# A change to a kernel

A Trainium2 kernel in raw Bass. Each change is traced through the code before it is run; then its result is given, and at the end why.

## The inputs

From the reference program:

~~~python
kernel_name = 'mk_gps_d1_gnn_r16_05cc9f'
~~~

The reference program's inputs, by name, type and shape:

~~~text
x: float32 [625, 1024]
src: int32 [20625]
dst: int32 [20625]
L0_gnn_W: float32 [1024, 1024]
L0_gnn_a: float32 [1, 2048]
L0_mix_w_qkv: float32 [3072, 1024]
L0_mix_w_out: float32 [1024, 1024]
L0_mix_b_out: float32 [1024]
L0_ffn_router_w: float32 [8, 1024]
L0_ffn_rg: float32 [8, 1024, 4096]
L0_ffn_ru: float32 [8, 1024, 4096]
L0_ffn_rd: float32 [8, 4096, 1024]
L0_ffn_sg: float32 [1024, 8192]
L0_ffn_su: float32 [1024, 8192]
L0_ffn_sd: float32 [8192, 1024]
~~~

## The kernel

This version passes the check below. Parts that the changes do not touch are left out, as marked.

~~~python
from contextlib import ExitStack
import numpy as np
import concourse.bass as bass
from concourse import mybir
F32 = mybir.dt.float32
F32R = mybir.dt.float32r
BF16 = mybir.dt.bfloat16
F16 = mybir.dt.float16
I32 = mybir.dt.int32
U32 = mybir.dt.uint32
ALU = mybir.AluOpType
ACT = mybir.ActivationFunctionType
# ... lines 13 to 15 left out
TP = 125
NT = N // TP
D = 1024
KT = D // P
HALF = 512
E = 8
CAP = int(1.25 * N / E)
GROWS = 112
# ... lines 24 to 34 left out
HEADS = 16
HD = 64
PAIRS = HEADS // 2
# ... lines 38 to 41 left out
Q = 4
U = 30
TOGETHER = 2
RING = 10
RAW = 3
BLK = 15
STEPS = E * Q
USED0 = RING + 1
ONE = 1
A0, X0, R0 = 0, 2, 6
T_BANK = (A0 + 1, A0)
TB = (5, 6, 7)
GW = 256
G_K, G_V, G_Q, G_OUT = 4, 8, 12, 16
ACT_CHUNKS = (3, 5, 7, 9, 12, 14, 16, 18, 21, 23, 25, 27)
SLOTS = 7
DVE_ONEHOTS = 2 * EG - len(ACT_CHUNKS)
# ... lines 59 to 65 stand in the diff
Q_PARTS = ((0, 1), (2,), (3,), ())
Q_BANK = (7, 2, 0, 3, 4, 1)
ATT_BANK = ((4, 1, 7), (2, 0, 3))
class Order:
    def __init__(self, s, gate, sd, rd, a_bank, s_bank):
        self.s, self.gate, self.sd, self.rd = s, gate, sd, rd
        self.a_bank = a_bank
        self.s_bank = s_bank
# ... lines 74 to 77 left out
    def shared(self, u):
        return self.s <= u < self.s + 4
    def source(self, u):
        def rows(half):
            return lambda t: t[:, half * 1024:(half + 1) * 1024]
        def columns(j):
            return lambda t: t[:].rearrange("p (k n) -> p k n", k=KT)[:, :, j * P:(j + 1) * P]
        if self.shared(u):
            return (self.s + (u - self.s) % 2 * 2) // 2, columns((u - self.s) // 2)
        return u // 2, rows(u % 2)
    def view(self, t, u):
        return t[:].rearrange("p (k n) -> p k n", k=KT) if self.shared(u) else t[:]
# ... lines 90 to 95 stand in the diff
    sems = {}
    def sem(name):
        if name not in sems:
            sems[name] = ctx.enter_context(nc.semaphore(name))
        return sems[name]
    cursor = [16512]
    def place(name, shape, dt, at=None):
        size = int(np.prod(shape[1:])) * mybir.dt.size(dt)
        size = (size + 31) // 32 * 32
        off = cursor[0] if at is None else at
        if at is None:
            cursor[0] += size
        return nc.alloc_sbuf_tensor_at(name, shape, dt, offset=off)
# ... lines 109 to 111 left out
    ident = place("ident", [P, P], F32)
# ... lines 113 to 125 left out
    c_hi = [place(f"c_hi{s}", [P, 1024], F32R) for s in range(RING)]
    c_lo = [place(f"c_lo{s}", [P, 1024], F32R) for s in range(RING)]
# ... lines 128 to 172 left out
    for i in range(2):
        buf_at.append(here())
        wT_hi.append(place(f"wT_hi{i}", [P, KT, GW], F32R))
        wT_lo.append(place(f"wT_lo{i}", [P, KT, GW], F32R))
    h_at = here()
    vv = place("vv", [TP, NT, PAIRS, VW], F32)
    h = place("h", [TP, NT, D], F32, at=h_at)
# ... lines 180 to 185 stand in the diff
    y = place("y", [TP, NT, D], F32, at=k_at)
    scr = place("scr", [TP, D], F32, at=k_at)
    tail_at = here()
    zt = [place(f"zt{i}", [TP, N], F32) for i in range(2)]
    KV = place("KV", [P, PAIRS, VW], F32)
    gscr = [place(f"gscr{i}", [TP, HALF], F32, at=tail_at + i * 2048) for i in range(2)]
    dn = place("dn", [TP, PAIRS, 2], F32, at=tail_at + 2 * 2048)
# ... lines 193 to 200 left out
    rr = {n: place("rr_" + n, [TP, 8], F32) for n in
# ... lines 202 to 226 left out
    S = place("S", [TP, NT, E, CAP], BF16, at=conv_at + 4 * 4096)
# ... lines 228 to 235 left out
    lgT = place("lgT", [2 * E, NP2], F32)
# ... lines 237 to 242 left out
    PS = [ctx.enter_context(nc.psum_tensor(f"ps{b}", [P, HALF], F32)) for b in range(8)]
    y_rows = nc.dram_tensor("y_rows", [N, D], F32).ap()
# ... lines 245 to 247 left out
    y_rows_t = y_rows.rearrange("(t p) d -> t p d", p=TP)
# ... lines 249 to 253 left out
    sd_v = sd.rearrange("(i k p) n -> i p k n", k=2, p=P)
# ... lines 255 to 280 left out
    def _(sp):
        sp.dma_start(src_i[:, 0:EC], src.rearrange("(p c) -> p c", p=TP)).then_inc(sem("src_in"), 16)
        sp.dma_start(dst_i[:, 0:EC], dst.rearrange("(p c) -> p c", p=TP)).then_inc(sem("dst_in"), 16)
        for t in range(NT):
            sp.dma_start(resid[:, t, :], x_t[t]).then_inc(sem("x_in"), 16)
        for n, v in enumerate(loads):
            if n in (2, 3):
                sp.wait_ge(sem("w_lo"), 2 * (n - 1))
            elif n >= 4:
# ... lines 290 to 313 stand in the diff
            step(E - 1, q, LAST if q == Q - 1 else STEP)
        for t in range(NT):
            sp.wait_ge(sem("sd_added"), count(E - 1, Q - 1, 2 * NT, 2 * t + 2 + ONE))
            sp.dma_start(out_t[t], resid[:, t, :]).then_inc(sem("out_stored"), 16)
        sp.wait_ge(sem("out_stored"), 16 * NT)
    @block.gpsimd
    def _(pool):
        chain = [0]
        def link(ins):
            chain[0] += 1
            ins.then_inc(sem("pool_chain"), 1)
            pool.wait_ge(sem("pool_chain"), chain[0])
# ... lines 326 to 336 left out
        link(nc.gpsimd.affine_select(out=ident[:], in_=ones[:], pattern=[[-1, P]], compare_op=ALU.is_equal,
                                     fill=0.0, base=0, channel_multiplier=1))
        link(nc.gpsimd.memset(ones_b[:], 1.0))
        link(nc.gpsimd.affine_select(out=tri[:], in_=ones_b[:], pattern=[[1, P]], compare_op=ALU.is_gt,
                                     fill=0.0, base=0, channel_multiplier=-1))
# ... lines 342 to 353 left out
        with pool.Fori(0, NG) as gr:
            pool.wait_ge(sem("digits"), gr * 2 + 2)
            nc.gpsimd.tensor_tensor(Ci[:, :, :, 0], Ci[:, :, :, 0], v_lo[:], ALU.add).then_inc(sem("counted"), 1)
            nc.gpsimd.tensor_tensor(Ci[:, :, :, 1], Ci[:, :, :, 1], v_int[:], ALU.add).then_inc(sem("counted"), 1)
        pool.wait_ge(sem("rwT_ps"), 1)
        pool.dma_start(b_bc[:], b_out.partition_broadcast(TP)).then_inc(sem("b_in"), 16)
        pool.wait_ge(sem("b_in"), 16)
        pool.wait_ge(sem("xn_done"), NT)
        for t in range(NT):
# ... lines 363 to 369 stand in the diff
        def gather():
            nc.gpsimd.indirect_dma_start(
                out=xg[:], out_offset=None, in_=y_rows,
                in_offset=bass.IndirectOffsetOnAxis(ap=tok_cur[:, 0:1], axis=0)).then_inc(sem("xg_in"), 16)
        link(nc.gpsimd.tensor_copy(tok_cur[0:CAP, :], tok_u[:, 0:1]))
        gather()
        def turn_over(e):
            pool.wait_ge(sem("rd_added"), e * (2 * Q) + 2)
# ... lines 378 to 382 left out
            nc.gpsimd.memset(eout[:], 0.0).then_inc(sem("eout_clear"), 1)
# ... lines 384 to 393 left out
        pool.wait_ge(sem("rd_added"), 2 * Q * E + 2)
# ... lines 395 to 403 left out
    def _(act):
# ... lines 405 to 438 left out
        def split_hi(n, part):
            act.wait_ge(sem("turned"), n + 1)
            nc.scalar.copy(part[0], part[2]).then_inc(sem("turned_hi"), 1)
        def w_part(g, i):
            split_hi(fill_w(g, i), weights_part(g, i))
        def feature_exp(n, parts, cols):
            act.wait_ge(sem("fm_done"), n + 1)
            if n >= 2:
                act.wait_ge(sem("fe_used"), n - 1)
# ... lines 448 to 457 left out
        nc.scalar.copy(rw_half(0), PS[7][:, 0:KT * E].rearrange("p (k n) -> p k n", k=KT)).then_inc(sem("rwT_hi"), 1)
# ... lines 459 to 474 left out
        for dt in range(NT):
# ... lines 476 to 478 left out
            nc.scalar.activation(zt[dt % 2][:], zt[dt % 2][:], ACT.Exp, scale=-1.0).then_inc(sem("ez_done"), 1)
# ... lines 480 to 513 left out
        for t in range(NT):
            act.wait_ge(sem("y_done"), t + 1)
            for j in (2 * t, 2 * t + 1):
                split_hi(YT0 + j, tokens_part(yT_hi, yT_lo, YT0 + j, j))
        def squares(t0, t1):
            for t in range(t0, t1):
                if t:
                    act.wait_ge(sem("ms_done"), t)
                nc.scalar.activation(sq[:], y[:, t, :], ACT.Square,
                                     accum_out=rr["ms"][:, t:t + 1]).then_inc(sem("ms_done"), 1)
        def rms_root():
            act.wait_ge(sem("rms_done"), 1)
            nc.scalar.activation(rr["r"][:, 0:NT], rr["ms"][:, 0:NT], ACT.Sqrt).then_inc(sem("rms_sqrt"), 1)
        def logits_out(hf):
            act.wait_ge(sem("lgT_ps"), hf + 1)
            o, w = HALVES[hf]
            nc.scalar.copy(lgT[:, o:o + w], PS[hf][0:2 * E, 0:w]).then_inc(sem("lgT_out"), 1)
# ... lines 531 to 537 stand in the diff
                act.wait_ge(sem("unit_used"), count(e, q, U, u + 1 - RING + USED0))
                nc.scalar.copy(order.view(c_hi[u % RING], u), part(raw[r % RAW])).then_inc(sem("hi_done"), 1)
            def silu_routed(b):
                act.wait_ge(sem("unit_used"), count(e, q, U, order.a_end[b] + USED0))
                act.wait_ge(sem("h_done"), count(e, q, 2, b + ONE))
                nc.scalar.activation(r_silu[:], PS[order.a_bank[b]][0:CAP, :], ACT.Silu).then_inc(sem("silu_done"), 1)
            def silu_shared(n):
                if n % 2 == 0:
                    act.wait_ge(sem("s_half"), count(e, q, 2, n // 2 + 1))
                else:
                    act.wait_ge(sem("unit_used"), count(e, q, U, order.s_end[n // 2] + USED0))
                act.wait_ge(sem("sh_mult"), count(e, q, 4, max(n - 1, 0) + ONE))
                w = HALVES[n % 2][1]
                nc.scalar.activation(s_silu[n % 2][:, 0:w], PS[order.s_bank[n]][:, 0:w],
                                     ACT.Silu).then_inc(sem("silu_done"), 1)
            def turned_hi(b):
                act.wait_ge(sem("t_done"), count(e, q, 2, b + 1))
                nc.scalar.copy(hT_hi[:, b * 4 * CAP:(b + 1) * 4 * CAP],
                               PS[T_BANK[b]][:, 0:4 * CAP]).then_inc(sem("thi_done"), 1)
            def tokens_hi(half):
                act.wait_ge(sem("xgT_ps"), e * 2 + (half + 1))
                nc.scalar.copy(xgT_hi[:, half * 4 * CAP:(half + 1) * 4 * CAP],
                               PS[A0 + half][:, 0:4 * CAP]).then_inc(sem("xg_hi"), 1)
            if order is LAST:
# ... lines 562 to 566 left out
                turned_hi(0)
                for u in range(21, 24):
                    hi(u)
                silu_routed(1)
                turned_hi(1)
                for u in range(24, 30):
                    hi(u)
# ... lines 574 to 607 stand in the diff
            silu_routed(0)
            for u in range(22, 28):
                hi(u)
            turned_hi(0)
            silu_routed(1)
            hi(28)
# ... lines 614 to 620 stand in the diff
        for q in range(Q):
            step(E - 1, q, LAST if q == Q - 1 else STEP)
    @block.vector
    def _(dve):
        chain = [0]
        def link(ins):
            chain[0] += 1
            ins.then_inc(sem("dve_chain"), 1)
            dve.wait_ge(sem("dve_chain"), chain[0])
        V = nc.vector
# ... lines 631 to 639 left out
        V.tensor_scalar(src_n[:], src_f[:], -1.0, None, ALU.mult).then_inc(sem("idx"), 1)
        V.tensor_scalar(dig_n[:], dig_f[:], -1.0, None, ALU.mult).then_inc(sem("indices"), 1)
# ... lines 642 to 654 left out
        def count_group(gr, first, between):
            for c in range(EG):
# ... lines 657 to 665 left out
                if c not in ACT_CHUNKS:
                    V.tensor_scalar(oh_s[c % SLOTS][:, 0:314], iota_h[:, 0:314], src_f[:, bass.ds(col, 1)],
                                    dig_f[:, bass.ds(col, 1)], ALU.is_equal, ALU.mult).then_inc(sem("onehot"), 1)
                if c in between:
                    between[c]()
        def first_layernorm(gr):
            def stats():
                for half in range(2):
                    V.bn_stats(st6[:, 0, half, :],
                               xf[:, bass.ds((gr - 1) * D + half * HALF, HALF)]).then_inc(sem("ln"), 1)
# ... lines 676 to 679 left out
                V.tensor_scalar(mv[:, 0, 1:2], mv[:, 0, 1:2], EPS, None, ALU.add).then_inc(sem("var_done"), 1)
            def apply():
# ... lines 682 to 684 left out
                V.tensor_scalar(xnf[:, bass.ds((gr - 1) * D, D)], xf[:, bass.ds((gr - 1) * D, D)], mv[:, 0, 0:1],
                                rstd[:, 0:1], ALU.subtract, ALU.mult).then_inc(sem("xn_done"), 1)
# ... lines 687 to 694 left out
        def split_lo(n, part):
            dve.wait_ge(sem("turned_hi"), n + 1)
            V.tensor_tensor(part[1], part[2], part[0].bitcast(F32), ALU.subtract).then_inc(sem("turned_lo"), 1)
# ... lines 698 to 710 left out
        for t in range(NT):
# ... lines 712 to 715 left out
            V.tensor_scalar(diag[:, t, :], ident[0:TP, 0:TP], al[:, t, 0:1], None,
                            ALU.mult).then_inc(sem("diag_done"), 1)
            if t < 4:
                w_part(G_K + 1, t)
        def feature_min(n, ps, parts, cols, scale=None):
# ... lines 721 to 727 left out
        def feature_map(n, ps, parts, cols, dest):
            dve.wait_ge(sem("fe_done"), n + 1)
            V.scalar_tensor_tensor(out=dest, in0=ps, scalar=0.0, in1=fe[n % 2][0:parts, 0:cols], op0=ALU.max,
                                   op1=ALU.add).then_inc(sem("fe_used"), 1)
        def k_map(half, t, g, between=None):
# ... lines 733 to 751 left out
        def edge_weights(dt):
            dve.wait_ge(sem("ez_done"), dt + 1)
            V.scalar_tensor_tensor(out=Cf[:, dt, 0:N], in0=zt[dt % 2][:], scalar=FMAX, in1=Ci[:, dt, 0:N],
                                   op0=ALU.min, op1=ALU.mult).then_inc(sem("ez_used"), 1)
        for dt in range(NT):
# ... lines 757 to 760 left out
            V.scalar_tensor_tensor(out=zt[dt % 2][:], in0=zt[dt % 2][:], scalar=SLOPE, in1=zt[dt % 2][:],
                                   op0=ALU.mult, op1=ALU.max).then_inc(sem("z_done"), 1)
# ... lines 763 to 773 left out
        for j in range(2 * NT):
# ... lines 775 to 780 left out
            V.tensor_scalar(gscr[j % 2][:], ps, rinv[:, t:t + 1], 0.0, ALU.mult, ALU.max).then_inc(sem("agg_used"), 1)
            dve.wait_ge(sem("agg_used"), j + 1)
            V.tensor_tensor(r, r, gscr[j % 2][:], ALU.add).then_inc(sem("agg_out"), 1)
            dve.wait_ge(sem("agg_out"), j + 1)
            dve.wait_ge(sem("fe_done"), nf + 1)
            V.scalar_tensor_tensor(out=r, in0=fe[nf % 2][0:TP, :], scalar=-1.0, in1=r, op0=ALU.add,
                                   op1=ALU.add).then_inc(sem("fe_used"), 1)
# ... lines 788 to 790 left out
        for part in Q_PARTS[0] + Q_PARTS[1]:
# ... lines 792 to 809 left out
        dve.sem_inc(sem("lo_done"), U)
        for i in range(4):
            w_part(G_OUT + 1, i)
        for t in range(NT + 1):
            if t < NT:
# ... lines 815 to 817 left out
                for ps, (j0, cnt) in zip(banks, TRIPLES):
                    V.tensor_scalar(dn[:, j0:j0 + cnt, :], ps[:, :, P:VW], 1e-6, None, ALU.add).then_inc(sem("dn"), 1)
# ... lines 820 to 832 left out
        def residual_add(half, t):
            dve.wait_ge(sem("proj"), proj_n(G_OUT + 2 * half + 1, t))
            r = resid[:, t, half * HALF:(half + 1) * HALF]
            V.tensor_tensor(r, PS[t][0:TP, :], r, ALU.add).then_inc(sem("o_out"), 1)
            dve.wait_ge(sem("o_out"), half * NT + t + 1)
            link(V.bn_stats(st6[:, t, half, :], r))
        def normalize(t):
            dve.wait_ge(sem("std_done"), NT + t + 1)
            link(V.reciprocal(rstd[:, t:t + 1], rstd[:, t:t + 1]))
            V.tensor_scalar(y[:, t, :], resid[:, t, :], mv[:, t, 0:1], rstd[:, t:t + 1], ALU.subtract,
                            ALU.mult).then_inc(sem("y_done"), 1)
# ... lines 844 to 851 left out
        for t in range(NT):
            residual_add(1, t)
            link(V.bn_aggr(mv[:, t, :], st6[:, t, :, :]))
            V.tensor_scalar(mv[:, t, 1:2], mv[:, t, 1:2], EPS, None, ALU.add).then_inc(sem("var_done"), 1)
            if t:
                normalize(t - 1)
        normalize(NT - 1)
        for j in range(2 * NT):
            split_lo(YT0 + j, tokens_part(yT_hi, yT_lo, YT0 + j, j))
        T = rt
# ... lines 862 to 876 stand in the diff
            link(V.tensor_reduce(rr["mx"][:, 0:NT], T["lg"][:], AXX, ALU.max))
            V.tensor_tensor(T["lg"][:], T["lg"][:], wide(rr["mx"]), ALU.subtract).then_inc(sem("lg_done"), 1)
            dve.wait_ge(sem("pr_done"), 1)
            link(V.tensor_reduce(rr["sum"][:, 0:NT], T["pr"][:], AXX, ALU.add))
            link(V.reciprocal(rr["sum"][:, 0:NT], rr["sum"][:, 0:NT]))
            link(V.tensor_tensor(T["pr"][:], T["pr"][:], wide(rr["sum"]), ALU.mult))
# ... lines 883 to 893 left out
            V.tensor_tensor(mask[:], T["oh1"][:], T["oh2"][:], ALU.add).then_inc(sem("mask_done"), 1)
            link(V.tensor_tensor(rr["den"][:, 0:NT], T["v8"][:, :, 0], T["v8"][:, :, 1], ALU.add))
            link(V.reciprocal(rr["den"][:, 0:NT], rr["den"][:, 0:NT]))
        def slots():
            dve.wait_ge(sem("rank_ps"), 1)
            dve.wait_ge(sem("mask_done"), 1)
            link(V.tensor_copy(T["rank"][:], PS[RANK_BANK][0:TP, 0:NT * E].rearrange("p (t e) -> p t e", t=NT)))
            link(V.tensor_scalar(T["t1"][:], T["rank"][:], 1.0, None, ALU.add))
            link(V.tensor_tensor(T["t1"][:], T["t1"][:], mask[:], ALU.mult))
            link(V.tensor_scalar(T["t1"][:], T["t1"][:], 1.0, None, ALU.subtract))
            te = T["t1"][:].rearrange("p t e -> p (t e)")
            V.tensor_tensor(S[:].rearrange("p t e c -> p (t e) c"), iotacap[:].unsqueeze(1).to_broadcast([TP, NT * E, CAP]),
                            te.unsqueeze(2).to_broadcast([TP, NT * E, CAP]), ALU.is_equal).then_inc(sem("S_done"), 1)
        def slot_tokens():
            dve.wait_ge(sem("tok_ps"), 1)
            link(V.tensor_copy(slot_tok[:], PS[TOK_BANK][0:CAP, 0:2 * E].rearrange("p (e two) -> p e two", two=2)[:, :, 0]))
            link(V.scalar_tensor_tensor(out=slot_tok[:], in0=PS[TOK_BANK][0:CAP, 0:2 * E].rearrange("p (e two) -> p e two", two=2)[:, :, 1],
                                        scalar=float(TP), in1=slot_tok[:], op0=ALU.mult, op1=ALU.add))
            V.tensor_copy(tok_u[:], slot_tok[:]).then_inc(sem("tok_done"), 1)
# ... lines 913 to 919 left out
                link(V.tensor_tensor(T["t1"][:], T[oh][:], T["keep"][:], ALU.mult))
                link(V.tensor_reduce(rr[kv_][:, 0:NT], T["t1"][:], AXX, ALU.add))
# ... lines 922 to 926 left out
        dve.wait_ge(sem("turned_lo"), YT0 + 2 * NT)
        V.memset(PS[R0][0:CAP, :], 0.0).then_inc(sem("rd_clear"), 1)
        V.memset(PS[R0 + 1][0:CAP, :], 0.0).then_inc(sem("rd_clear"), 1)
        dve.wait_ge(sem("rd_clear"), 2)
        def routed_add(used, cleared):
            dve.wait_ge(sem("unit_used"), used)
            dve.wait_ge(sem("eout_clear"), cleared)
            for half in range(2):
                r = eout[:, half * HALF:(half + 1) * HALF]
                V.tensor_tensor(r, PS[R0 + half][0:CAP, :], r, ALU.add).then_inc(sem("rd_added"), 1)
        def choices_add(t0, t1):
            for t in range(t0, t1):
                for c in range(2):
# ... lines 940 to 946 stand in the diff
                V.tensor_tensor(order.view(c_lo[u % RING], u), part(raw[r % RAW]),
                                order.view(c_hi[u % RING], u).bitcast(F32), ALU.subtract).then_inc(sem("lo_done"), 1)
            def routed_inner(b):
                dve.wait_ge(sem("silu_done"), count(e, q, 6, order.silu_r + b + 1))
                V.tensor_tensor(r_h[b][:], PS[order.a_bank[b] + 1][0:CAP, :], r_silu[:], ALU.mult).then_inc(sem("h_done"), 1)
            def shared_inner(n):
                j, hf = divmod(n, 2)
                o, w = HALVES[hf]
                dve.wait_ge(sem("silu_done"), count(e, q, 6, order.silu_s + n + 1))
                V.tensor_tensor(s_h[hf][:, 0:w], PS[order.s_bank[n] + 1][:, 0:w], s_silu[hf][:, 0:w],
                                ALU.mult).then_inc(sem("sh_mult"), 1)
                dve.wait_ge(sem("sh_mult"), count(e, q, 4, n + 1 + ONE))
                V.tensor_copy(sh_hi[:, j, o:o + w], s_h[hf][:, 0:w]).then_inc(sem("sh_hi_done"), 1)
                dve.wait_ge(sem("sh_hi_done"), count(e, q, 4, n + 1))
                V.tensor_tensor(sh_lo[:, j, o:o + w], s_h[hf][:, 0:w], sh_hi[:, j, o:o + w].bitcast(F32),
                                ALU.subtract).then_inc(sem("sh_ready"), 1)
            def turned_lo(b):
                s = slice(b * 4 * CAP, (b + 1) * 4 * CAP)
                dve.wait_ge(sem("thi_done"), count(e, q, 2, b + 1))
                V.tensor_tensor(hT_lo[:, s], PS[T_BANK[b]][:, 0:4 * CAP], hT_hi[:, s].bitcast(F32),
                                ALU.subtract).then_inc(sem("tlo_done"), 1)
            def tokens_lo(half):
                s = slice(half * 4 * CAP, (half + 1) * 4 * CAP)
                dve.wait_ge(sem("xg_hi"), e * 2 + (half + 1))
                V.tensor_tensor(xgT_lo[:, s], PS[A0 + half][:, 0:4 * CAP], xgT_hi[:, s].bitcast(F32),
                                ALU.subtract).then_inc(sem("xgT_ready"), 1)
            def shared_add(n):
                t, half = divmod(n, 2)
                r = resid[:, t, half * HALF:(half + 1) * HALF]
                dve.wait_ge(sem("sd_done"), count(e, q, 2 * NT, n + 1))
                V.tensor_tensor(r, PS[X0 + n % 4][0:TP, :], r, ALU.add).then_inc(sem("sd_added"), 1)
            cleared = e + (1 if q == 0 else 2)
            if order is LAST:
# ... lines 980 to 997 left out
                shared_inner(1)
                choices_add(0, 2)
                shared_inner(2)
                choices_add(2, 3)
                shared_inner(3)
                for n in range(2 * NT):
                    if n >= 4 and n % 2 == 0 and n // 2 + 1 < NT:
# ... lines 1005 to 1039 stand in the diff
            routed_inner(0)
            for u in range(22, 27):
                lo(u)
            shared_add(0)
            lo(27)
            turned_lo(0)
# ... lines 1046 to 1048 left out
            lo(28)
            shared_add(3)
            lo(29)
            for n in range(4, 2 * NT):
                shared_add(n)
            turned_lo(1)
# ... lines 1055 to 1061 stand in the diff
        for q in range(Q):
            step(E - 1, q, LAST if q == Q - 1 else STEP)
    @block.tensor
    def _(pe):
        MM = nc.tensor.matmul
        TR = nc.tensor.transpose
# ... lines 1068 to 1093 left out
        def turn_tokens(n, src_, j):
            if n >= len(fill_banks(n)):
                pe.wait_ge(sem("turned_lo"), n + 1 - len(fill_banks(n)))
# ... lines 1097 to 1100 left out
        def turn(g, i):
# ... lines 1102 to 1105 left out
            pe.wait_ge(sem("turned_lo"), max(n - 1, 2 * NT))
# ... lines 1107 to 1111 left out
        def group_ready(g):
            if g < G_K:
                pe.wait_ge(sem("w_lo"), g + 1)
            else:
                pe.wait_ge(sem("turned_lo"), fill_w(g, 3) + 1)
# ... lines 1117 to 1129 left out
        pe.wait_ge(sem("turned_lo"), 2 * NT)
# ... lines 1131 to 1134 left out
        for g in range(G_K):
            group_ready(g)
            for t in range(NT):
                if g == 0:
                    pe.wait_ge(sem("turned_lo"), 2 * t + 2)
# ... lines 1140 to 1144 left out
        for g in range(G_K, G_V):
            group_ready(g)
            for t in range(NT):
                if g == G_K:
                    pe.wait_ge(sem("h_out"), NT + t + 1)
                if g == G_K + 2:
                    pe.wait_ge(sem("fe_used"), t + 1)
# ... lines 1152 to 1167 left out
        for j in range(2 * NT):
            t, half = divmod(j, 2)
            if j == 1:
                pe.wait_ge(sem("fe_used"), 2 * NT)
# ... lines 1172 to 1177 left out
            if j == 0:
                pe.wait_ge(sem("fe_used"), 2 * NT - 1)
# ... lines 1180 to 1194 left out
        for n in range(2 * PAIRS):
# ... lines 1196 to 1202 left out
            if n >= 6:
                pe.wait_ge(sem("fe_used"), FE_Q + n - 5)
# ... lines 1205 to 1225 left out
        pe.wait_ge(sem("fe_used"), FE_Q + 2 * PAIRS)
# ... lines 1227 to 1239 left out
        for g in range(G_OUT, G_OUT + 4):
            group_ready(g)
            for t in range(NT):
                if g == G_OUT:
                    pe.wait_ge(sem("turned_lo"), OUT0 + 2 * t + 2)
# ... lines 1245 to 1250 left out
        pe.sem_inc(sem("unit_used"), USED0)
        for j in range(2 * NT):
            pe.wait_ge(sem("y_done"), j // 2 + 1)
            turn_tokens(YT0 + j, y[:, j // 2, :], j)
        pe.wait_ge(sem("turned_lo"), YT0 + 2 * NT)
        pe.wait_ge(sem("o_out"), 2 * NT)
        pe.wait_ge(sem("const_done"), 1)
        for hf, (o, w) in enumerate(HALVES):
            for k in range(KT):
                lw = rwT[:, k * 2 * E:k * 2 * E + P]
# ... lines 1261 to 1270 stand in the diff
                for s in range(t + 1):
                    m = MM(PS[RANK_BANK][0:TP, t * E:(t + 1) * E], (tri if s == t else ones_b)[0:TP, 0:TP], mask[:, s, :],
                           start=(s == 0), stop=(s == t))
            m.then_inc(sem("rank_ps"), 1)
        def slot_tokens():
            pe.wait_ge(sem("S_done"), 1)
            for e in range(E):
                for t in range(NT):
# ... lines 1279 to 1289 stand in the diff
                for i in parts:
                    for k in range(KT):
                        u = order.gate[b] + 4 * i + k // 2
                        if k % 2 == 0:
                            split(u)
# ... lines 1295 to 1307 stand in the diff
                        c = slice(k * P, (k + 1) * P)
                        m = three(PS[order.s_bank[n] + i][:, 0:w], c_hi[u % RING][:, c], c_lo[u % RING][:, c],
                                  yT_hi[:, k, o:o + w], yT_lo[:, k, o:o + w], k == 0, k == KT - 1)
                    if hf:
                        m.then_inc(sem("unit_used"), 1)
                if not hf:
                    m.then_inc(sem("s_half"), 1)
            def turn_inner(b):
                for k in range(4):
                    m = TR(PS[T_BANK[b]][:, k * CAP:(k + 1) * CAP], r_h[b][:, k * P:(k + 1) * P],
                           ident[0:CAP, 0:CAP])
                    if b == 1 and k == 0 and order is STEP:
                        m.then_inc(sem("unit_used"), 1)
                m.then_inc(sem("t_done"), 1)
            def turn_expert():
                pe.wait_ge(sem("xg_in"), e * 16 + 16)
                pe.wait_ge(sem("tlo_done"), count(e, q, 2, ONE))
                for half in range(2):
                    for k in range(4):
                        c = (4 * half + k) * P
                        m = TR(PS[A0 + half][:, k * CAP:(k + 1) * CAP], xg[0:CAP, c:c + P], ident[0:CAP, 0:CAP])
                    m.then_inc(sem("xgT_ps"), 1)
            def shared_down(n, tiles=(0, 1)):
                t, half = divmod(n, 2)
                if n >= 4:
                    pe.wait_ge(sem("sd_added"), count(e, q, 2 * NT, n - 3 + ONE))
                c = slice(half * HALF, (half + 1) * HALF)
                for j in tiles:
                    u = order.sd + j
                    split(u)
                    ts = slice(t * TP, (t + 1) * TP)
                    m = three(PS[X0 + n % 4][0:TP, :], sh_hi[:, j, ts], sh_lo[:, j, ts],
                              c_hi[u % RING][:, c], c_lo[u % RING][:, c], j == 0, j == 1)
                    if n == 2 * NT - 1 and j == 0:
                        m.then_inc(sem("unit_used"), 1)
                if 1 in tiles:
                    m.then_inc(sem("sd_done"), 1)
            def routed_down(k0, k1):
                for k in range(k0, k1):
                    u = order.rd + k
                    if k % 4 == 0:
                        pe.wait_ge(sem("tlo_done"), count(e, q, 2, k // 4 + 1 + ONE))
                    split(u)
                    xs = slice(k * CAP, (k + 1) * CAP)
                    for half in range(2):
                        c = slice(half * HALF, (half + 1) * HALF)
                        m = three(PS[R0 + half][0:CAP, :], hT_hi[:, xs], hT_lo[:, xs],
                                  c_hi[u % RING][:, c], c_lo[u % RING][:, c], k == 0, k == 7)
                    m.then_inc(sem("unit_used"), 1)
            if order is LAST:
                pe.wait_ge(sem("tlo_done"), count(e, q, 2, ONE))
                routed_up(0)
                pe.wait_ge(sem("sd_added"), count(e, q, 2 * NT, ONE))
                routed_up(1, (0,))
                pe.wait_ge(sem("h_done"), count(e, q, 2, 1 + ONE))
                turn_inner(0)
                routed_up(1, (1,))
                pe.wait_ge(sem("rd_added"), count(e, q, 2, 2))
                routed_down(0, 2)
                pe.wait_ge(sem("h_done"), count(e, q, 2, 2 + ONE))
# ... lines 1368 to 1371 left out
                pe.wait_ge(sem("rd_added"), count(e, q, 2, 4))
                shared_up(2)
                shared_up(3)
                pe.wait_ge(sem("sh_ready"), count(e, q, 4, 2))
                for n in range(4):
                    shared_down(n, (0,))
                pe.wait_ge(sem("sh_ready"), count(e, q, 4, 4))
                for n in range(2 * NT):
# ... lines 1380 to 1397 stand in the diff
            pe.wait_ge(sem("tlo_done"), count(e, q, 2, ONE))
            routed_up(0)
            pe.wait_ge(sem("sh_mult"), count(e, q, 4, 3 + ONE))
            routed_up(1)
            pe.wait_ge(sem("h_done"), count(e, q, 2, 1 + ONE))
            turn_inner(0)
            pe.wait_ge(sem("sh_ready"), count(e, q, 4, 4))
            for n in range(2 * NT):
                shared_down(n)
            pe.wait_ge(sem("h_done"), count(e, q, 2, 2 + ONE))
# ... lines 1408 to 1414 stand in the diff
        for q in range(Q):
            step(E - 1, q, LAST if q == Q - 1 else STEP)
    ctx.close()
_INS = ["x", "src", "dst", "L0_gnn_W", "L0_gnn_a", "L0_mix_w_qkv", "L0_mix_w_out", "L0_mix_b_out",
        "L0_ffn_router_w", "L0_ffn_rg", "L0_ffn_ru", "L0_ffn_rd", "L0_ffn_sg", "L0_ffn_su", "L0_ffn_sd"]
# ... lines 1420 to 1434 left out
~~~

## The check

Each version is built for the chip and then run in the instruction-level simulator with its race detector on. The run must end, and the outputs must be finite and agree with the reference within bounds. A version can fail by a data race, a semaphore race, a deadlock, NaN or inf, wrong values, a read of memory that it has not written, or a refusal by the build. The simulator fills memory that was never written with NaN and refuses most reads of bytes that still belong to an earlier tile. The race detector takes semaphore waits and drains, with what follows from them, as order. Queue order serves between TensorE's matmuls and transposes, except in the row-tile case below; on another engine it does not order a compute instruction's write after an earlier compute instruction's read, whatever the distance. It also counts as data races, when nothing orders them, two engines on one PSUM bank and 32-partition quadrant, reads included; two matmuls from different row tiles of one tiling mode into one bank and quadrant; and two Pool instructions in which different Q7 cores both read or both write the same 16 partitions, the cores being counted from each operand's start partition. A wait on an engine's compute instruction covers its earlier compute instructions. Most reads of SBUF or PSUM bytes last written under another tensor's name are refused, padding included.

## Change 1, to the kernel above

~~~diff
--- before.py
+++ after.py
@@ -59,7 +59,7 @@
 VW = P + 2
 FE_Q = 4 * NT
 TRIPLES = ((0, 3), (3, 3), (6, 2))
-RANK_BANK, TOK_BANK = 0, 1
+RANK_BANK, TOK_BANK, LG_BANK = 0, 1, 5
 AGG_BANK = (7, 0, 1, 2)
 V_BANK = (3, 4, 1, 2, 0)
 KV_BANK = (3, 4, 1)
@@ -90,6 +90,7 @@
 def count(e, q, per_step, n):
     return e * (Q * per_step) + (q * per_step + n)
 STEP = Order(s=0, gate=(4, 12), sd=20, rd=22, a_bank=(A0, R0), s_bank=(X0, X0 + 2, R0, X0))
+FIRST = Order(s=0, sd=4, gate=(6, 14), rd=22, a_bank=(A0, X0), s_bank=(X0, X0 + 2, R0, A0))
 LAST = Order(s=24, gate=(0, 8), sd=28, rd=16, a_bank=(A0, X0), s_bank=(X0, X0 + 2, R0, A0))
 def build(nc, x, src, dst, W, a, w_qkv, w_out, b_out, router_w, rg, ru, rd, sg, su, sd, out):
     ctx = ExitStack()
@@ -180,6 +181,7 @@
     xn = place("xn", [TP, NT, D], F32, at=h_at)
     att = [place(f"att{i}", [TP, D], F32, at=h_at + i * 4 * D) for i in range(2)]
     sq = place("sq", [TP, D], F32, at=h_at + 2 * 4 * D)
+    sq_v = place("sq_v", [TP, D], F32, at=h_at + 3 * 4 * D)
     k_at = here()
     kk = place("kk", [TP, NT, D], F32)
     qT = place("qT", [P, PAIRS, NP2], F32, at=k_at)
@@ -290,24 +292,30 @@
                 sp.wait_ge(sem("turned"), fill_w(2 * n - 3, 3) + 1)
             d = wl[n % 2][:].rearrange("p (k n) -> p k n", k=v.shape[1])
             sp.dma_start(d, v).then_inc(sem(f"wl_in{n % 2}"), 16)
-        for t in range(NT):
-            sp.wait_ge(sem("y_done"), t + 1)
-            sp.dma_start(y_rows_t[t], y[:, t, :]).then_inc(sem("y_stored"), 16)
-        sp.wait_ge(sem("fe_used"), FE_Q + 2 * PAIRS)
-        def step(e, q, order=STEP):
+        def step(e, q, order=STEP, part=slice(None)):
             shared = [sg_v[e * Q + q], su_v[e * Q + q]]
             inner = [v[e, q * 2 + b][:, 4 * i:4 * i + 4, :] for b in range(2) for v in (rg_v, ru_v) for i in range(2)]
             down = [rd_v[e, q][:, 2 * r:2 * r + 2, :] for r in range(4)]
-            blocks = (shared + inner + [sd_v[e * Q + q]] + down if order is STEP else
-                      inner + down + shared + [sd_v[e * Q + q]])
-            for b, v in enumerate(blocks):
+            over = [sd_v[e * Q + q]]
+            blocks = {STEP: shared + inner + over + down, FIRST: shared + over + inner + down,
+                      LAST: inner + down + shared + over}[order]
+            for b, v in list(enumerate(blocks))[part]:
                 if b >= RAW:
                     sp.wait_ge(sem("lo_done"), count(e, q, U, U + order.last_unit[b - RAW] + 1))
                 else:
                     sp.wait_ge(sem("lo_done"), count(e, q, U, STEP.last_unit[b - RAW + BLK] + 1))
                 sp.dma_start(raw[b % RAW][:].rearrange("p (k n) -> p k n", k=v.shape[1]),
                              v).then_inc(sem(f"raw_in{b % RAW}"), 16)
-        with sp.Fori(0, E - 1) as e:
+        sp.wait_ge(sem("fe_used"), FE_Q + 2 * PAIRS)
+        step(0, 0, FIRST, slice(0, RAW))
+        for t in range(NT):
+            sp.wait_ge(sem("y_done"), t + 1)
+            for rows in (slice(0, GROWS), slice(GROWS, TP)):
+                sp.dma_start(y_rows_t[t, rows], y[rows, t, :]).then_inc(sem("y_stored"), 16)
+        step(0, 0, FIRST, slice(RAW, BLK))
+        for q in range(1, Q):
+            step(0, q)
+        with sp.Fori(1, E - 1) as e:
             for q in range(Q):
                 step(e, q)
         for q in range(Q):
@@ -363,7 +371,7 @@
             nc.gpsimd.tensor_tensor(resid[:, t, :], resid[:, t, :], b_bc[:], ALU.add).then_inc(sem("biased"), 1)
         pool.wait_ge(sem("agg_ps"), 2 * NT)
         nc.gpsimd.memset(vv[:, :, :, P:VW], 1.0).then_inc(sem("v_ones"), 1)
-        pool.wait_ge(sem("y_stored"), 16 * NT)
+        pool.wait_ge(sem("y_stored"), 2 * 16 * NT)
         link(nc.gpsimd.memset(eout[:], 0.0))
         pool.sem_inc(sem("eout_clear"), 1)
         pool.wait_ge(sem("tok_done"), 1)
@@ -531,7 +539,7 @@
         def softmax_exp():
             act.wait_ge(sem("lg_done"), 1)
             nc.scalar.activation(rt["pr"][:], rt["lg"][:], ACT.Exp).then_inc(sem("pr_done"), 1)
-        def step(e, q, order=STEP, routing=False):
+        def step(e, q, order=STEP):
             def hi(u):
                 r, part = order.source(u)
                 act.wait_ge(sem(f"raw_in{r % RAW}"), count(e, q, 16 * BLK // RAW, 16 * (r // RAW + 1)))
@@ -574,34 +582,55 @@
                 for n in range(4):
                     silu_shared(n)
                 return
-            if routing:
+            if order is FIRST:
                 hi(0)
                 hi(1)
-                squares(0, 2)
+                squares(0, 1)
                 logits_out(0)
+                squares(1, 2)
                 logits_out(1)
-                squares(2, NT)
+                squares(2, 3)
                 rms_root()
                 hi(2)
                 softmax_exp()
                 hi(3)
-            else:
-                for u in range(10):
+                act.wait_ge(sem("eout_clear"), 1)
+                silu_shared(0)
+                silu_shared(1)
+                act.wait_ge(sem("tok_ps"), 1)
+                hi(4)
+                hi(5)
+                silu_shared(2)
+                for u in range(6, 10):
                     hi(u)
+                hi(10)
+                hi(11)
+                silu_shared(3)
+                hi(12)
+                hi(13)
+                tokens_hi(0)
+                tokens_hi(1)
+                for u in range(14, 24):
+                    hi(u)
+                silu_routed(0)
+                for u in range(24, 27):
+                    hi(u)
+                turned_hi(0)
+                for u in range(27, 30):
+                    hi(u)
+                silu_routed(1)
+                turned_hi(1)
+                return
+            for u in range(10):
+                hi(u)
             silu_shared(0)
             silu_shared(1)
-            if routing:
-                act.wait_ge(sem("tok_ps"), 1)
-                for u in range(4, 10):
-                    hi(u)
-                silu_shared(2)
             if q == 0:
                 tokens_hi(0)
                 tokens_hi(1)
             hi(10)
             hi(11)
-            if not routing:
-                silu_shared(2)
+            silu_shared(2)
             silu_shared(3)
             for u in range(12, 22):
                 hi(u)
@@ -614,7 +643,7 @@
             hi(29)
             turned_hi(1)
         for q in range(Q):
-            step(0, q, routing=(q == 0))
+            step(0, q, FIRST if q == 0 else STEP)
         with act.Fori(1, E - 1) as e:
             for q in range(Q):
                 step(e, q)
@@ -862,15 +891,19 @@
         bc = [TP, NT, E]
         def wide(v):
             return v[:, 0:NT].unsqueeze(2).to_broadcast(bc)
+        def squares(t0, t1):
+            for t in range(t0, t1):
+                link(V.tensor_tensor_reduce(out=sq_v[:], in0=y[:, t, :], in1=y[:, t, :], scale=1.0, scalar=0.0,
+                                            op0=ALU.mult, op1=ALU.add, accum_out=rr["ms"][:, t:t + 1]))
         def rsqrt_squares():
-            dve.wait_ge(sem("ms_done"), NT)
+            dve.wait_ge(sem("ms_done"), 3)
             V.tensor_scalar(rr["ms"][:, 0:NT], rr["ms"][:, 0:NT], 1.0 / D, RMS_EPS, ALU.mult,
                             ALU.add).then_inc(sem("rms_done"), 1)
             dve.wait_ge(sem("rms_sqrt"), 1)
             link(V.reciprocal(rr["r"][:, 0:NT], rr["r"][:, 0:NT]))
         def choose():
             dve.wait_ge(sem("lg_ps"), 1)
-            lgs = PS[4][0:TP, 0:NT * 2 * E].rearrange("p (t two e) -> p t two e", t=NT, two=2)
+            lgs = PS[LG_BANK][0:TP, 0:NT * 2 * E].rearrange("p (t two e) -> p t two e", t=NT, two=2)
             link(V.tensor_copy(T["lg"][:], lgs[:, :, 0, :]))
             link(V.tensor_tensor(T["lg"][:], T["lg"][:], lgs[:, :, 1, :], ALU.add))
             link(V.tensor_tensor(T["lg"][:], T["lg"][:], wide(rr["r"]), ALU.mult))
@@ -940,7 +973,7 @@
                     dve.wait_ge(sem(f"g_in{c}_{t}"), 16)
                     link(V.scalar_tensor_tensor(out=resid[:, t, :], in0=got[c][t][0:TP, :], scalar=wts[:, c, t:t + 1],
                                                 in1=resid[:, t, :], op0=ALU.mult, op1=ALU.add))
-        def step(e, q, order=STEP, routing=False):
+        def step(e, q, order=STEP):
             def lo(u):
                 r, part = order.source(u)
                 dve.wait_ge(sem("hi_done"), count(e, q, U, u + 1))
@@ -1005,35 +1038,58 @@
                         choices_add(n // 2 + 1, n // 2 + 2)
                     shared_add(n)
                 return
-            if routing:
+            if order is FIRST:
                 lo(0)
                 lo(1)
-                routed_add(count(e, q, U, USED0), cleared)
+                squares(3, NT)
                 rsqrt_squares()
                 choose()
                 lo(2)
+                routed_add(count(e, q, U, USED0), cleared)
+                slots()
                 lo(3)
-                slots()
                 shared_inner(0)
                 slot_tokens()
                 shared_inner(1)
                 choice_rows()
-                for u in range(4, 10):
+                lo(4)
+                lo(5)
+                shared_inner(2)
+                for u in range(6, 10):
                     lo(u)
-                shared_inner(2)
-            else:
-                for u in range(10):
+                lo(10)
+                lo(11)
+                shared_inner(3)
+                lo(12)
+                lo(13)
+                for n in range(2 * NT):
+                    if n == 6:
+                        tokens_lo(0)
+                        tokens_lo(1)
+                    shared_add(n)
+                for u in range(14, 22):
                     lo(u)
-                routed_add(count(e, q, U, USED0), cleared)
-                shared_inner(0)
-                shared_inner(1)
+                routed_inner(0)
+                for u in range(22, 27):
+                    lo(u)
+                turned_lo(0)
+                lo(27)
+                lo(28)
+                routed_inner(1)
+                lo(29)
+                turned_lo(1)
+                return
+            for u in range(10):
+                lo(u)
+            routed_add(count(e, q, U, USED0), cleared)
+            shared_inner(0)
+            shared_inner(1)
             if q == 0:
                 tokens_lo(0)
                 tokens_lo(1)
             lo(10)
             lo(11)
-            if not routing:
-                shared_inner(2)
+            shared_inner(2)
             shared_inner(3)
             for u in range(12, 22):
                 lo(u)
@@ -1055,7 +1111,7 @@
         for name in ("h_done", "sh_mult", "tlo_done", "sd_added"):
             dve.sem_inc(sem(name), ONE)
         for q in range(Q):
-            step(0, q, routing=(q == 0))
+            step(0, q, FIRST if q == 0 else STEP)
         with dve.Fori(1, E - 1) as e:
             for q in range(Q):
                 step(e, q)
@@ -1261,10 +1317,11 @@
                 MM(PS[hf][:, 0:w], lw, yT_hi[:, k, o:o + w], start=(k == 0), stop=False)
                 m = MM(PS[hf][:, 0:w], lw, yT_lo[:, k, o:o + w], start=False, stop=(k == KT - 1))
             m.then_inc(sem("lgT_ps"), 1)
-        pe.wait_ge(sem("lgT_out"), 2)
-        for t in range(NT):
-            m = TR(PS[4][0:TP, t * 2 * E:(t + 1) * 2 * E], lgT[:, t * TP:(t + 1) * TP], ident[0:2 * E, 0:2 * E])
-        m.then_inc(sem("lg_ps"), 1)
+        def turn_logits():
+            pe.wait_ge(sem("lgT_out"), 2)
+            for t in range(NT):
+                m = TR(PS[LG_BANK][0:TP, t * 2 * E:(t + 1) * 2 * E], lgT[:, t * TP:(t + 1) * TP], ident[0:2 * E, 0:2 * E])
+            m.then_inc(sem("lg_ps"), 1)
         def ranks():
             pe.wait_ge(sem("mask_done"), 1)
             for t in range(NT):
@@ -1279,11 +1336,13 @@
                     m = MM(PS[TOK_BANK][0:CAP, 2 * e:2 * e + 2], S[:, t, e, :], tok_b[:, t, :],
                            start=(t == 0), stop=(t == NT - 1))
             m.then_inc(sem("tok_ps"), 1)
-        def step(e, q, order=STEP, routing=False):
+        def step(e, q, order=STEP):
             def split(u):
                 pe.wait_ge(sem("lo_done"), count(e, q, U, U + u + 1))
-            def three(out_, l_hi, l_lo, r_hi, r_lo, first, last):
-                MM(out_, l_hi, r_hi, start=first, stop=False)
+            def three(out_, l_hi, l_lo, r_hi, r_lo, first, last, used=False):
+                m = MM(out_, l_hi, r_hi, start=first, stop=False)
+                if used:
+                    m.then_inc(sem("unit_used"), 1)
                 MM(out_, l_hi, r_lo, start=False, stop=False)
                 return MM(out_, l_lo, r_hi, start=False, stop=last)
             def routed_up(b, parts=(0, 1)):
@@ -1295,13 +1354,16 @@
                         c = slice((k % 2) * HALF, (k % 2 + 1) * HALF)
                         xs = slice(k * CAP, (k + 1) * CAP)
                         m = three(PS[order.a_bank[b] + i][0:CAP, :], xgT_hi[:, xs], xgT_lo[:, xs],
-                                  c_hi[u % RING][:, c], c_lo[u % RING][:, c], k == 0, k == KT - 1)
+                                  c_hi[u % RING][:, c], c_lo[u % RING][:, c], k == 0, k == KT - 1,
+                                  used=(order is FIRST and b == 0 and i == 0 and k == 0))
                         if k % 2:
                             m.then_inc(sem("unit_used"), 1)
-            def shared_up(n):
+            def shared_up(n, between=None):
                 j, hf = divmod(n, 2)
                 o, w = HALVES[hf]
                 for i in range(2):
+                    if i and between:
+                        between()
                     u = order.s + 2 * j + i
                     split(u)
                     for k in range(KT):
@@ -1380,18 +1442,39 @@
                     shared_down(n, (1,) if n < 4 else (0, 1))
                 return
             pe.wait_ge(sem("sd_added"), count(e, q, 2 * NT, ONE))
+            if order is FIRST:
+                shared_up(0, between=turn_logits)
+                shared_up(1, between=ranks)
+                pe.wait_ge(sem("rd_added"), count(e, q, 2, 2))
+                shared_up(2, between=slot_tokens)
+                pe.wait_ge(sem("tok_done"), 1)
+                shared_up(3)
+                pe.wait_ge(sem("sh_ready"), count(e, q, 4, 2))
+                for n in range(4):
+                    shared_down(n, (0,))
+                pe.wait_ge(sem("sh_ready"), count(e, q, 4, 4))
+                for n in range(2 * NT):
+                    if n == 6:
+                        turn_expert()
+                    shared_down(n, (1,) if n < 4 else (0, 1))
+                pe.wait_ge(sem("xgT_ready"), 2)
+                routed_up(0)
+                pe.wait_ge(sem("sd_added"), count(e, q, 2 * NT, 2 * NT + ONE))
+                routed_up(1, (0,))
+                pe.wait_ge(sem("h_done"), count(e, q, 2, 1 + ONE))
+                turn_inner(0)
+                routed_up(1, (1,))
+                routed_down(0, 2)
+                pe.wait_ge(sem("h_done"), count(e, q, 2, 2 + ONE))
+                turn_inner(1)
+                routed_down(2, 8)
+                return
             shared_up(0)
-            if routing:
-                ranks()
             shared_up(1)
-            if routing:
-                slot_tokens()
-            elif q == 0:
+            if q == 0:
                 turn_expert()
             pe.wait_ge(sem("rd_added"), count(e, q, 2, 2))
             shared_up(2)
-            if routing:
-                turn_expert()
             pe.wait_ge(sem("sh_mult"), count(e, q, 4, 1 + ONE))
             shared_up(3)
             pe.wait_ge(sem("xgT_ready"), e * 2 + 2)
@@ -1408,7 +1491,7 @@
             turn_inner(1)
             routed_down(0, 8)
         for q in range(Q):
-            step(0, q, routing=(q == 0))
+            step(0, q, FIRST if q == 0 else STEP)
         with pe.Fori(1, E - 1) as e:
             for q in range(Q):
                 step(e, q)
~~~

### Trace

1. The diff, in order.
   - `LG_BANK` = 5.
   - Order `FIRST`: `s=0, sd=4, gate=(6,14), rd=22`, a banks 0/2, s banks 2/4/6/0.
   - `sq_v`: 4096 bytes inside the `h` region.
   - SP: block order per Order, three raw loads ahead of the y stores, each y store split in two.
   - Pool: `y_stored` threshold doubled.
   - ACT: a FIRST branch with an `eout_clear` wait, squares 0 to 2 only.
   - DVE: squares 3 and 4, `ms_done` 3, logits read from bank 5, `routed_add` after `choose`, a FIRST branch.
   - PE: `turn_logits` deferred, `used=` increment, `between` hooks, a FIRST branch.

2. Block and unit numbering. FIRST blocks are shared 0,1; sd 2; inner 3..10; down 11..14. `source` gives units 0,2 to block 0 and 1,3 to block 1; units 4,5 are block 2; 6..21 are blocks 3..10; 22..29 are blocks 11..14. `gate[b] + 4*i + k//2` gives 6..13 and 14..21. All agree. SP's use of `STEP.last_unit` for q=1 concerns blocks 12..14, which hold units 24..29 in both orders. The lines computing `last_unit`, `a_end`, `s_end` and `silu_*` are left out; nothing printed contradicts values that follow from the arguments.

3. Does `unit_used` rise 30 times, in unit order? `shared_up(1)` and `(3)` give 4. `shared_down(9)` with j=0 gives the fifth. The `used` matmul at b=0, i=0, k=0 gives the sixth, covering unit 5 after all shared_down matmuls, since TensorE matmuls complete in program order. `k % 2` then gives 8+8, and `routed_down` gives 8. The sum is 30. `turn_inner` adds none because the order is not STEP. The q=1 `routed_add` waits for 30+11=41, exactly the full count.

4. Squares. ACT produces `ms` columns 0..2, ending `ms_done` at 3. DVE links columns 3 and 4 on its own chain, then waits `ms_done` 3. Every column is written before `tensor_scalar` reads it. `tensor_tensor_reduce` has fp32 SBUF operands on 125 partitions from partition 0, which start in one quadrant. `sq_v` lies at offset 12288..16384 of `h`; `att` takes 0..8192 and `sq` 8192..12288. `vv`, the older tenant, was consumed before the output projection, whose results DVE has already waited for through `proj`. No printed buffer collides; other placements are left out.

5. Is y kept until its stores and readers finish? Each y store makes two DMAs, 112 and 13 rows, so 2·16·NT = 160 is the full count and Pool waits for precisely that. `eout_clear` follows. ACT takes `eout_clear` 1 before `silu_shared(0)`, and DVE takes it in `routed_add` before `slots` and `shared_inner(0)`. ACT's silus also follow `rms_done`, hence DVE's y reads. `choose` now writes before the wait; the placement of `rt` is left out, so an overlap with y cannot be shown.

6. Raw loads ahead of `y_done`. They keep `fe_used` at FE_Q+2*PAIRS, and `lo_done` thresholds 26, 28, 30, met by DVE's `sem_inc` of U. Raw's address is left out. The retained `fe_used` wait is the printed guard against an older tenant, but anything living until the output projection would be exposed; this remains a risk rather than a finding.

7. Bank 5. Its earlier user is the `TB` rotation, drained by `turned_lo` YT0+2*NT. `turn_logits` writes it, and `choose` reads it before `mask_done`. `shared_up(1)` i=1 writes bank 4+1=5 only after `ranks` has waited `mask_done`. Banks 0 and 1: `lgT_out` 2 precedes `ranks`; `slots` reads rank bank 0 before `S_done`; `tok_done` precedes `shared_up(3)` on banks 0,1. Banks 6,7: `rd_added` 2 precedes `shared_up(2)`.

8. Later banks. `sh_ready` 2 frees banks 2..5 for `shared_down(0..3,(0,))`. `sh_ready` 4 frees 0,1 for `turn_expert` and 6,7 for `routed_down`. For n=4 the wait is sd_added 2, after `shared_add(0)`; the last, n=9, waits 7. `xgT_ready` 2 frees banks 0,1 for `routed_up(0)`, and sd_added 11 frees banks 2,3. `turn_inner(0)` in bank 1 follows h_done 2 and `turn_inner(1)` in bank 0 follows h_done 3. Open accumulation groups sit in separate banks, so no start clears another's bits; the Trainium skill's PSUM page makes that clearing bank-wide per quadrant.

9. Deadlock, first half. ACT: hi 0,1, squares, logits, then `rms_root` needs DVE after lo 1, which is free. DVE `choose` needs lg_ps, given after unit 0, and `pr_done`, given after hi 2. `slots` needs `rank_ps`, issued after shared_up(1) i=0. PE then needs rd_added from DVE, which precedes `slots` and needs only lo 2. `slot_tokens` needs S_done and unit 2, both available. ACT's tok_ps wait comes after silu 0 and 1, whose units 0 and 1 are used without it. This half moves.

10. Deadlock, middle. hi(13) needs units 0..3 used, reached after `shared_up(3)`, which needs only lo 3. Then DVE adds 0..5; PE passes n=4 and n=5, turns the expert at n=6, and ACT's `tokens_hi` comes before hi(14). DVE's `tokens_lo` at n=6 therefore gets `xg_hi`. hi(14) needs five units, given at n=9. No cycle forms.

11. Deadlock, tail. hi(23) needs units 0..13, given by `routed_up(0)`, whose lo 13 is done early. hi(26) needs unit 16, in `routed_up(1,(0,))`, which needs lo 17 only. `turned_hi(0)` follows `turn_inner(0)`, which needs h_done from DVE after lo 21. hi(29) needs unit 19 from `routed_up(1,(1,))`. `silu_routed(1)` and `turned_lo(1)` follow in matching order, with lo 29 before `turned_lo(1)` and `routed_down(2,8)` last. It drains.

12. Handover to STEP at q=1. sd_added is 11 at its first wait. Banks 2,3 were freed by h_done 3 inside FIRST. tlo_done 3 protects bank 0 and `hT`. `silu_done` totals six, as STEP expects.

13. The S overlay. ACT's hi(4) stays behind `tok_ps` and DVE's lo(4) behind `choice_rows`, so the converted slots are not overwritten before S is consumed.

14. Forecast: no printed line yields a fault. The riskiest new access is the early raw load, closed so far as printed by `sp.wait_ge(sem("fe_used"), FE_Q + 2 * PAIRS)`. A hidden overlay still in use after that wait would make it a data race. A pass is expected.

Verdict before the run: it passes the check (chance of passing: 79 in 100).

### Result

The version passed the check. It also gave the right result on a Trainium2 chip.

## Why change 1 passed

A near version failed with a data race:

~~~text
PsumBankConflict: PSUM bank conflict (core 0): PE WRITE(ps4) and the earlier DVE READ(ps4) both use PSUM bank 4, partitions 0-31, and nothing orders them: the earlier instruction is DVE instruction #652 and engine PE is only synchronized with DVE instructions through #644.
Prior Instruction I-4665 : DVE TensorTensor wait:S[dve_chain]>=51 out=[dt.float32@rt_lg_177_set:[[40, 125], [1, 40]]] in=[dt.float32@rt_lg_177_set:[[40, 125], [1, 40]], dt.float32@ps4_set+8:[[512, 125], [16, 5], [1, 8]]] op=AluOpType.add  update:S[dve_chain]++1
[cut]
~~~

From that version to this one (the hunks that bear on the fault; 5 others are left out):

~~~diff
--- before.py
+++ after.py
@@ -60,5 +60,5 @@
 FE_Q = 4 * NT
 TRIPLES = ((0, 3), (3, 3), (6, 2))
-RANK_BANK, TOK_BANK = 0, 1
+RANK_BANK, TOK_BANK, LG_BANK = 0, 1, 5
 AGG_BANK = (7, 0, 1, 2)
 V_BANK = (3, 4, 1, 2, 0)
@@ -902,5 +904,5 @@
         def choose():
             dve.wait_ge(sem("lg_ps"), 1)
-            lgs = PS[4][0:TP, 0:NT * 2 * E].rearrange("p (t two e) -> p t two e", t=NT, two=2)
+            lgs = PS[LG_BANK][0:TP, 0:NT * 2 * E].rearrange("p (t two e) -> p t two e", t=NT, two=2)
             link(V.tensor_copy(T["lg"][:], lgs[:, :, 0, :]))
             link(V.tensor_tensor(T["lg"][:], T["lg"][:], lgs[:, :, 1, :], ALU.add))
@@ -1318,5 +1321,5 @@
             pe.wait_ge(sem("lgT_out"), 2)
             for t in range(NT):
-                m = TR(PS[4][0:TP, t * 2 * E:(t + 1) * 2 * E], lgT[:, t * TP:(t + 1) * TP], ident[0:2 * E, 0:2 * E])
+                m = TR(PS[LG_BANK][0:TP, t * 2 * E:(t + 1) * 2 * E], lgT[:, t * TP:(t + 1) * TP], ident[0:2 * E, 0:2 * E])
             m.then_inc(sem("lg_ps"), 1)
         def ranks():
~~~

The easiest place to break was the bank that holds the logits. `turn_logits` fills it between the two halves of `shared_up(0)`, and `choose` reads it on DVE. Then `shared_up(1, between=ranks)` writes banks 4 and 5, because `s_bank[1]` is `X0 + 2`, which is 4.

Its i=0 matmuls into bank 4 wait only for `split(0)`, which a copy of unit 0 meets before `choose`. The hook runs only at `if i and between:`. So the `mask_done` wait in `ranks` comes before the writes to bank 5 but after those to bank 4. `mask_done` is raised after the logit reads, so `LG_BANK` = 5 is ordered.

The near version had `PS[4]` in both `turn_logits` and `choose`. Its message names the DVE add reading `ps4` into `rt_lg_177_set`, instruction #652, and says PE is synchronized with DVE only through #644. It does not identify the PE write; it is likely the i=0 part of `shared_up(1)`.

The deciding rule, two engines on one bank and 32-partition quadrant, comes from the message, and the Trainium skill's PSUM page describes the same collision as a hardware error. The chip result is right for this version; the near one on a chip is not run.

The trace in hindsight. The forecast was right. Step 7 decided it: bank 5 is rewritten at i=1, after `ranks` has waited `mask_done`.

- Step 9, "needs only lo 2", is false: `routed_add` also waits `unit_used` and `eout_clear`, the latter behind the y stores.
- Step 10, "needs only lo 3", is false: `tok_done` 1 is waited before `shared_up(3)`.
- Step 11, "needs lo 17 only", is false: `sd_added` 11 is waited before `routed_up(1, (0,))`; DVE makes its ten adds before `lo(14)`, so no cycle forms.

Steps 5 and 6 left open the placement of `rt` and raw; those lines are left out. The run reported no fault from either placement.

To carry over. When a small PSUM result is produced between parts of a matmul sequence, check every later write to its bank against the first wait on its reader: a hook at i=1 guards only the second bank of the pair.
